# A change to a kernel

A Trainium2 kernel in raw Bass. Each change is traced through the code before it is run; then its result is given, and at the end why.

## The inputs

From the reference program:

~~~python
kernel_name = 'mk_gnn_resnorm_d4_gnn_r64_7b1b7d'
~~~

The reference program's inputs, by name, type and shape:

~~~text
x: float32 [50000, 128]
src: int32 [12500]
dst: int32 [12500]
edge_attr_128: float32 [12500, 128]
edge_weight: float32 [12500]
L0_gnn_W_conv: float32 [128, 128]
L0_gnn_b_conv: float32 [128]
L0_gnn_W_aggr: float32 [256, 128]
L0_gnn_b_aggr: float32 [128]
L1_gnn_weight: float32 [128, 128]
L1_gnn_bias: float32 [128]
L2_gnn_u: float32 [1, 128]
L2_gnn_W1: float32 [256, 128]
L2_gnn_b1: float32 [128]
L2_gnn_g1: float32 [128]
L2_gnn_be1: float32 [128]
L2_gnn_W2: float32 [256, 128]
L2_gnn_b2: float32 [128]
L2_gnn_g2: float32 [128]
L2_gnn_be2: float32 [128]
L3_gnn_W: float32 [128, 128]
L3_gnn_b: float32 [128]
~~~

## The kernel

This version passes the check below. Parts that the changes do not touch are left out, as marked.

~~~python
import numpy as np
import concourse.bass as bass
from concourse import mybir
from contextlib import ExitStack
P = 128
D = 128
G = 7
NODES, EDGES = 50000, 12500
NT = 392
NG = NT // G
NPAD = P * NT
ET = 98
# ... lines 13 to 15 left out
CW = 132
# ... lines 17 to 22 left out
class Step:
    def __init__(self, sem, lead=0, base=0):
        self.sem, self.lead, self.base = sem, lead, base
    def done(self, q):
        return q + (1 + self.lead + self.base)
    def prev(self, q):
        return q + (self.lead + self.base)
    def prev2(self, q):
        return q + (self.lead + self.base - 1)
class Mark:
    def __init__(self, sem, at):
        self.sem, self.at = sem, at
# ... lines 35 to 37 left out
    def __init__(self, sem, per, base=0):
        self.sem, self.per, self.base = sem, per, base
    def at(self, q, j):
        return q * self.per + (self.base * self.per + j)
    def done(self, q):
        return self.at(q, self.per)
    def prev(self, q):
        return self.at(q, 0)
def build(nc, x, xT, edge_attr, dst1, src, weight, W_conv_T, b_conv, W_aggr, b_aggr, W_l1, b_l1,
# ... lines 47 to 52 left out
    with ctx:
# ... lines 54 to 57 left out
        def step(name, lead=0):
            return Step(sem(name), lead)
        def dram(name, shape, dt=f32):
            return nc.dram_tensor(name, shape, dt, kind="Internal").ap()
        def scratch(i):
            return WK[:, i, :].rearrange("p (k f) -> p k f", k=G)
# ... lines 64 to 72 left out
        WK = sb("WK", [P, 12, G * D])
        XM = sb("XM", [P, G, CW])
# ... lines 75 to 97 left out
        MASK = sb("MASK", [P, NT])
# ... lines 99 to 104 left out
        SS1, SD1, R1, SS2, SD2, R2, RM, SS3, SD3, R3, NDD, EM, CS, RW = (small[:, n, :] for n in range(14))
# ... lines 106 to 122 left out
        KP, KS = WK[:, 3, 256:256 + ET], WK[:, 3, 384:384 + ET]
        RR = RCD[:, :]
        LK = WK[:, 6, 0:2 * ET].rearrange("p (t c) -> p t c", c=2)
        ones_t = WK[:, 6, 2 * ET:2 * ET + NT]
        rt = WK[0:1, 6, 0:6 * D].rearrange("a (r f) -> a r f", r=6)
        rest = WK[0:1, 6, 5 * D:6 * D]
        parts = WK[0:1, 2, 512:512 + 3 * D // 2].bitcast(bf16).rearrange("a (r f) -> a r f", r=3)
        GM, GP = WK[:, 7, 0:D + 1], WK[:, 7, 256:256 + D]
        iota_i = WK[:, 5, 0:NT].bitcast(i32)
        iota_h = WK[:, 5, NT:NT + NT // 2].bitcast(f16)
        OHP = WK[:, 10, :].bitcast(f16)[:, 0:4 * P].rearrange("p (a b c) -> p a b c", a=2, b=2)
        OHT = WK[:, 11, :].bitcast(f16)[:, 0:4 * NT].rearrange("p (a b c) -> p a b c", a=2, b=2)
        deg = WK[:, 7, 0:NT]; degout = WK[:, 8, 0:NT]
        cum = WK[:, 7, NT:2 * NT]; posn = WK[:, 8, NT:2 * NT]
        tabs = WK[:, 9, 0:2 * NT].rearrange("p (t c) -> p t c", c=2)
        tri = WK[:, 6, 0:P]
        carried = sem("waits_carried")
        consts = sem("constants_made")
        s_keys, s_wts, s_w32 = sem("keys_loaded"), sem("weights_loaded"), sem("previous_keys_loaded")
        vlink, glink = sem("vector_link"), sem("gpsimd_link")
        def marks(name, n):
            s_ = sem(name)
            return [Mark(s_, m + 1) for m in range(n)]
        (zeros, keys_f, idx_ready, comp_ready, lk_diag, cmask0, hist_out, rowtot, tab_ready, ns_in, ns_ready,
         bn_v1, bn_t1, bn_done1, gr, gr_p, bn_v2, bn_t2, bn_done2) = marks("vector_events", 19)
        (comp_mm, keys_T, lk_mm, rowoff, bn_b1, gr_mm, gr_q, bn_b2) = marks("tensor_events", 8)
        (ns_sq, bn_a1, bn_a2) = marks("scalar_events", 3)
        (cmask, mask1) = marks("gpsimd_events", 2)
        oh, ohmm = step("onehots_built"), step("onehots_counted", 1)
# ... lines 152 to 158 stand in the diff
        ag_st = [sem("agg_stored0"), sem("agg_stored1")]
        bd_l, bd_mm, bd_r, bd_sc = sem("boundary_rows_loaded"), sem("boundary_product"), sem("boundary_rows_ready"), sem("boundary_scattered")
        edge_sems, counted = {}, {}
        def edge_steps(*names):
            out_ = {}
            for k in names:
                if k not in edge_sems:
                    edge_sems[k], counted[k] = sem("edges_" + k), 0
                out_[k] = Step(edge_sems[k], 1 if k in ("raw", "y", "s", "eaT", "T", "z") else 0, counted[k])
                counted[k] += EG
            return out_
        xs = edge_steps("ix", "T", "aT", "mm", "raw", "ys")
        lk = edge_steps("ix")
        s1 = edge_steps("ix", "c", "rc", "nd", "y", "sq", "sqrt", "r", "rw", "x1")
        s2 = edge_steps("ix", "a", "a2", "s", "bn", "ag", "sqrt", "r", "x2", "keep", "eaT", "eaTc", "xT", "xTc", "z1", "zc", "sq", "stat", "em")
        d1 = edge_steps("ix", "T", "aT", "mm", "c", "rc", "nd", "y", "sq", "sqrt", "r", "x1", "a", "s", "bn", "ag", "sqrt2", "r2", "x2")
        s4 = edge_steps("ix", "cp", "T", "aT", "mm", "z")
        h1 = edge_steps("v1", "v", "exp", "t", "s1")
        s5 = edge_steps("v1", "v", "exp", "t", "s1", "s", "bn", "ag", "rw")
        d3 = edge_steps("v1", "v", "exp", "t", "s", "bn", "ag", "u", "u2", "bn2", "ag2", "o")
        lk_use = step("lookup_used", 1)
        gathered = [sem("gathered0"), sem("gathered1")]
        s2_ea = [sem("edge_features0"), sem("edge_features1")]
        bn_v, bn_t, bn_done, bn_b, bn_a = (bn_v1, bn_v2), (bn_t1, bn_t2), (bn_done1, bn_done2), (bn_b1, bn_b2), (bn_a1, bn_a2)
        d1_p, d1_st = sem("d1_sums"), sem("d1_stored")
        d2 = {k: step("d2_" + k, 1 if k in ("z", "T") else 0) for k in ("T", "aT", "mm", "z", "sq", "stat", "em")}
        d2_x, d2_p, d2_st = [sem("d2_x0"), sem("d2_x1")], [sem("d2_p0"), sem("d2_p1")], [sem("d2_stored0"), sem("d2_stored1")]
        p2 = {k: step("p2_" + k, 1 if k in ("t", "o") else 0) for k in ("T", "xT", "neg", "exp", "t", "bn", "ag", "u", "sq", "o")}
        for k in ("mm", "s"):
            p2[k] = Step(p1[k].sem, p1[k].lead, NG + 1)
# ... lines 189 to 195 left out
        def wait(eng, st, value):
            eng.wait_ge(st.sem if isinstance(st, (Step, Chain)) else st, value)
        def hold(eng):
            eng.sem_inc(carried, 1)
        def over(t):
            return t.unsqueeze(1).broadcast_to([P, G, D])
        def span(q):
            return bass.ds(q * G, G)
# ... lines 204 to 210 left out
        def _(sp):
# ... lines 212 to 224 left out
            def p1_load(q, u):
                wait(sp, p1["mm"], p1["mm"].prev2(q))
                sp.dma_start(WK[:, u, :], xT[bass.ds(q, 1), :, :].rearrange("a p c -> p (a c)")).then_inc(p1_x[u], 16)
            def p1_store(q, u):
                wait(sp, p1["x2"], p1["x2"].done(q))
                sp.dma_start(x2_dram[bass.ds(q, 1), :, :].rearrange("a p c -> p (a c)"), WK[:, 4 + u, :]).then_inc(p1_st[u], 16)
            def table_view(n, q, width):
                return table[n].rearrange("(t p) w -> p t w", p=P)[:, span(q), 0:width]
# ... lines 233 to 252 left out
            for n in range(4):
                sp.dma_start(x2_dram[NG + n, :, :].rearrange("p (k f) -> p k f", k=G), XM[:, :, 0:D]).then_inc(zgroup, 16)
# ... lines 255 to 258 left out
            def keys_load(q, u):
                wait(sp, eq_built, eq_built.prev2(q))
# ... lines 261 to 286 left out
            with sp.Fori(0, EG // 2) as i:
                for u in (0, 1):
                    q = i * 2 + u
                    wait(sp, s2["eaT"], s2["eaT"].prev2(q))
                    sp.dma_start(scratch(10 + u), edge_attr.rearrange("(t p) f -> p t f", p=P)[:, span(q), :]).then_inc(s2_ea[u], 16)
# ... lines 292 to 294 left out
            wait(sp, p1["gram"], p1["gram"].prev(NG))
            for u in (0, 1):
                sp.wait_ge(p1_x[u], 16 * (NG // 2 + 1))
            def d1_load(q):
                wait(sp, d1["s"], d1["s"].prev(q))
                sp.dma_start(XM[:, :, :], table_view(0, q, CW)).then_inc(d1_p, 16)
                sp.dma_start(scratch(1), table_view(1, q, D)).then_inc(d1_p, 16)
            def loop_f(q, i, u, more):
# ... lines 303 to 305 left out
                wait(sp, d1["x2"], d1["x2"].done(q))
# ... lines 307 to 312 left out
            def d2_load(q, u):
                wait(sp, d2["T"], d2["T"].prev2(q))
                sp.dma_start(WK[:, u, :], xd_dram[bass.ds(q, 1), :, :].rearrange("a p c -> p (a c)")).then_inc(d2_x[u], 16)
                wait(sp, d2["z"], d2["z"].prev2(q))
                sp.dma_start(scratch(3 + u), table_view(2, q, D)).then_inc(d2_p[u], 16)
            def loop_g(q, i, u, more):
                if more:
                    d2_load(q + 1, 1 - u)
                wait(sp, d2["z"], d2["z"].done(q))
# ... lines 322 to 324 left out
            def p2_load(q, u):
                wait(sp, p2["t"], p2["t"].prev2(q))
                sp.dma_start(WK[:, u, :], x2_dram[bass.ds(q, 1), :, :].rearrange("a p c -> p (a c)")).then_inc(p2_x[u], 16)
            def p2_store(q, u):
                wait(sp, p2["o"], p2["o"].done(q))
                sp.dma_start(out.rearrange("(p t) f -> p t f", p=P)[:, span(q), :], GS[:, u, :, 0:D]).then_inc(p2_st[u], 16)
# ... lines 331 to 334 left out
            wait(sp, d2["stat"], d2["stat"].prev(EG))
# ... lines 336 to 339 left out
            wait(sp, p2["t"], p2["t"].done(0))
# ... lines 341 to 373 left out
        def _(pool):
# ... lines 375 to 383 left out
            def gather_group(q, u, ix, index, rows_of, width):
                hold(pool)
                pool.tensor_copy(IX[:, u, :], index[:, span(q)]).then_inc(ix.sem, 1)
# ... lines 387 to 392 left out
            with pool.Fori(0, EG // 2) as i:
                for u in (0, 1):
                    q = i * 2 + u
                    wait(pool, xs["raw"], xs["raw"].prev2(q))
                    wait(pool, xs["T"], xs["T"].prev2(q))
                    gather_group(q, u, xs["ix"], SRCI, x, D)
# ... lines 399 to 402 left out
            pool.affine_select(out=MASK[:, :], in_=MASK[:, :], compare_op=ALU.is_gt, fill=0.0,
                               base=NODES, pattern=[[-1, NT]], channel_multiplier=-NT).then_inc(mask1.sem, 1)
            pool.wait_ge(tab_stored, 16)
            with pool.Fori(0, EG // 2) as i:
                for u in (0, 1):
                    q = i * 2 + u
                    wait(pool, lk_use, lk_use.prev2(q))
# ... lines 410 to 417 left out
            with pool.Fori(0, EG // 2) as i:
                for u in (0, 1):
                    q = i * 2 + u
                    wait(pool, s1["y"], s1["y"].prev2(q))
                    gather_group(q, u, s1["ix"], POSI, table[0], CW)
            scatter_boundary(1, D)
            with pool.Fori(0, EG // 2) as i:
                for u in (0, 1):
                    q = i * 2 + u
                    wait(pool, s2["s"], s2["s"].prev2(q))
                    gather_group(q, u, s2["ix"], POSI, table[1], D)
            wait(pool, s2["s"], s2["s"].prev(EG))
            with pool.Fori(0, EG // 2) as i:
                for u in (0, 1):
                    q = i * 2 + u
                    wait(pool, d1["T"], d1["T"].prev2(q))
                    gather_group(q, u, d1["ix"], DSTI, x, D)
                    bn_done1.passed(pool)
                    wait(pool, h1["s1"], h1["s1"].prev(q))
                    pool.tensor_tensor(scratch(9), Z[:, span(q), :], over(bn1B[:, 0, :]), ALU.mult).then_inc(h1["v1"].sem, 1)
# ... lines 438 to 441 left out
            with pool.Fori(0, EG // 2) as i:
                for u in (0, 1):
                    q = i * 2 + u
                    wait(pool, s4["z"], s4["z"].prev2(q))
                    gather_group(q, u, s4["ix"], POSI, table[2], D)
            def p2_add(q, u):
                wait(pool, p2["exp"], p2["exp"].done(q))
                pool.tensor_tensor(scratch(3), scratch(3), scratch(u), ALU.add).then_inc(p2["t"].sem, 1)
            wait(pool, s4["z"], s4["z"].prev(EG))
            pool.sem_inc(p2["t"].sem, 1)
# ... lines 452 to 454 left out
            with pool.Fori(0, EG // 2) as i:
                for u in (0, 1):
                    q = i * 2 + u
                    wait(pool, s5["s1"], s5["s1"].prev(q))
                    pool.tensor_tensor(scratch(9), Z[:, span(q), :], over(bn2B[:, 0, :]), ALU.mult).then_inc(s5["v1"].sem, 1)
# ... lines 460 to 463 left out
            with pool.Fori(0, EG // 2) as i:
                for u in (0, 1):
# ... lines 466 to 474 left out
                    pool.tensor_tensor(XM[:, :, 0:D], XM[:, :, 0:D], scratch(8), ALU.add).then_inc(d3["u2"].sem, 1)
# ... lines 476 to 484 left out
        def _(pe):
# ... lines 486 to 490 left out
            for st in (ohmm, p1["mm"], s2["eaT"], xs["T"], d2["T"]):
                pe.sem_inc(st.sem, 1)
# ... lines 493 to 506 left out
            with pe.Fori(0, EG // 2) as i:
                for u in (0, 1):
                    q = i * 2 + u
                    wait(pe, gathered[u], i * (16 * G) + (0 * 8 * G * EG + 16 * G))
                    wait(pe, xs["aT"], xs["aT"].prev(q))
                    for k in range(G):
                        last = pe.transpose(pYt[:, k, :], GS[:, u, k, 0:D], ident[:, :])
                    last.then_inc(xs["T"].sem, 1)
# ... lines 515 to 521 left out
                    wait(pe, xs["ys"], xs["ys"].prev(q))
                    wait(pe, xs["aT"], xs["aT"].done(q))
# ... lines 524 to 526 left out
                    last.then_inc(xs["mm"].sem, 1)
# ... lines 528 to 532 left out
            def p1_mm(q, h, u, to=pX, by_turns=False):
                wait(pe, p1_x[u], h * 16 + 16)
                wait(pe, p1["s"], p1["s"].prev2(q) if by_turns else p1["s"].prev(q))
# ... lines 536 to 538 left out
                last.then_inc(p1["mm"].sem, 1)
            def p1_gram(q):
                wait(pe, p1["xm"], p1["xm"].done(q))
                for k in range(G):
                    last = mm(acc[:, 0, 0:D + 1], XM[:, k, 0:D], XM[:, k, 0:D + 1], start=False, stop=False, skip_group_check=True)
                last.then_inc(p1["gram"].sem, 1)
# ... lines 545 to 600 left out
            def loop_e(q, i, u, more):
                wait(pe, s2["eaTc"], s2["eaTc"].done(q))
                wait(pe, s2["x2"], s2["x2"].done(q))
# ... lines 604 to 644 left out
                last.then_inc(d1["mm"].sem, 1)
# ... lines 646 to 657 left out
            def g_transpose(q, h, u):
                wait(pe, d2_x[u], h * 16 + 16)
                wait(pe, d2["z"], d2["z"].prev(q))
                for k in range(G):
                    last = pe.transpose(pXt[:, k, :], scratch(u)[:, k, :], ident[:, :])
                last.then_inc(d2["T"].sem, 1)
                wait(pe, s4["aT"], s4["aT"].prev(q))
                wait(pe, s4["cp"], s4["cp"].done(q))
                for k in range(G):
                    last = pe.transpose(pYt[:, k, :], scratch(M)[:, k, :], ident[:, :])
                last.then_inc(s4["T"].sem, 1)
            def loop_g(q, i, u, more):
                wait(pe, d2["aT"], d2["aT"].done(q))
                for k in range(G):
                    last = mm(pXt[:, k, :], scratch(2)[:, k, :], w2a[:, :], start=True, stop=True)
                last.then_inc(d2["mm"].sem, 1)
                wait(pe, s4["z"], s4["z"].prev(q))
                wait(pe, s4["aT"], s4["aT"].done(q))
                for k in range(G):
                    last = mm(pZt[:, k, :], scratch(WAT)[:, k, :], w2a[:, :], start=True, stop=True)
                last.then_inc(s4["mm"].sem, 1)
                if more:
                    g_transpose(q + 1, i + u, 1 - u)
                wait(pe, d2["em"], d2["em"].done(q))
                wait(pe, d2["sq"], d2["sq"].done(q))
# ... lines 683 to 685 left out
                last.then_inc(d2["stat"].sem, 1)
# ... lines 687 to 696 left out
            def p2_transpose(q, h, u):
                wait(pe, p2_x[u], h * 16 + 16)
                wait(pe, p2["xT"], p2["xT"].prev(q))
                for k in range(G):
                    last = pe.transpose(pXt[:, k, :], scratch(u)[:, k, :], ident[:, :])
                last.then_inc(p2["T"].sem, 1)
            def p2_product(q):
                wait(pe, p2["s"], p2["s"].prev(q))
                wait(pe, p2["xT"], p2["xT"].done(q))
# ... lines 706 to 708 left out
                last.then_inc(p2["mm"].sem, 1)
            def p2_group(q, h, u):
                p2_product(q + 2)
                p2_transpose(q + 3, h, u)
            pe.wait_ge(bias_l, 32)
            p2_transpose(0, 0, 0)
            p2_product(0)
            p2_transpose(1, 0, 1)
            p2_product(1)
            p2_transpose(2, 1, 0)
            def loop_h(q, i, u, more):
                agg_sums(3, q)
                if more:
                    p2_group(q + 1, i + 2, u)
                agg_product(3, q, w3)
            p2_group(0, 1, 1)
            each_group(pe, loop_h)
            boundary(3, D)
            with pe.Fori(0, EG // 2) as i:
                for u in (0, 1):
                    q = i * 2 + u
                    for n in range(3):
                        r = (q * 3) + (EG + n)
                        p2_group(r, i * 3 + (EG // 2 + (3 * u + n + 3) // 2), (u + n + 1) % 2)
        @block.scalar
        def _(act):
            A = act.activation
            def square_sums(src_t, junk, ss, st):
                for k in range(G):
# ... lines 738 to 743 stand in the diff
                hold(act)
                square_sums(tiles(of), scratch(2 + u), SS1, p1["sq"])
                wait(act, p1["sq"], p1["sq"].done(q))
                wait(act, p1["r"], p1["r"].prev(q))
                hold(act)
                A(SD1, SS1, ACT.Sqrt, bias=eps_ln[:, 0:1], scale=1.0 / D).then_inc(p1["sqrt"].sem, 1)
            def p1_second(q, u):
                wait(act, p1["gram"], p1["gram"].prev(q))
                wait(act, p1["sqrt2"], p1["sqrt2"].prev(q))
                wait(act, p1["s"], p1["s"].done(q))
                hold(act)
                square_sums(scratch(2 + u), XM, SS2, p1["sq2"])
                wait(act, p1["sq2"], p1["sq2"].done(q))
# ... lines 757 to 762 stand in the diff
                hold(act)
                A(scratch(EQF), EQ[:, span(q), :], ACT.Copy).then_inc(ag["eqf"].sem, 1)
            def agg_sums(n, q):
                a = q + n * EG
                wait(act, ag["mmP"], ag["mmP"].prev(a))
                wait(act, ag["mmT"], ag["mmT"].done(a))
                hold(act)
                A(scratch(WAT), pYt, ACT.Copy).then_inc(ag["aT"].sem, 1)
            def agg_rows(n, q, i, u):
                a = q + n * EG
                wait(act, ag_st[u], (i + n * (EG // 2)) * 16)
                wait(act, ag["mmP"], ag["mmP"].done(a))
                if n == 0:
                    wait(act, ag["cnt"], ag["cnt"].done(a))
                hold(act)
                A(PT[:, u, :, 0:D], pZt, ACT.Copy).then_inc(ag["p"].sem, 1)
# ... lines 779 to 785 stand in the diff
                    q = i * 2 + u
                    wait(act, gathered[u], i * (16 * G) + (0 * 8 * G * EG + 16 * G))
                    hold(act)
                    A(Z[:, span(q), :], GS[:, u, :, 0:D], ACT.Copy).then_inc(xs["raw"].sem, 1)
                    wait(act, xs["mm"], xs["mm"].prev(q))
                    wait(act, xs["T"], xs["T"].done(q))
                    hold(act)
                    A(scratch(WAT), pYt, ACT.Copy).then_inc(xs["aT"].sem, 1)
                    wait(act, xs["mm"], xs["mm"].done(q))
                    hold(act)
                    A(YS[:, span(q), :], pZt, ACT.Copy).then_inc(xs["ys"].sem, 1)
            comp_ready.passed(act)
            act.wait_ge(tab_stored, 16)
            p1_first(0, 0)
            with act.Fori(0, EG // 2) as i:
                for u in (0, 1):
                    q = i * 2 + u
                    p1_first(q + 1, 1 - u, (pY, pX)[u])
                    p1_second(q, u)
            ns_in.passed(act)
            A(NS[:, :], RR, ACT.Sqrt).then_inc(ns_sq.sem, 1)
            ns_ready.passed(act)
            def loop_c(q, i, u, more):
                if more:
                    p1_second(q + (EG + 1), 1 - u)
                agg_sums(0, q)
                if more:
                    wait(act, ag["cnt"], ag["cnt"].done(q))
                    agg_eq(0, q + 1)
# ... lines 815 to 821 left out
            def s1_degree(q):
                wait(act, s1["y"], s1["y"].prev(q))
                wait(act, s1["rc"], s1["rc"].done(q))
                hold(act)
                A(ND[:, span(q)], RC[:, span(q)], ACT.Sqrt).then_inc(s1["nd"].sem, 1)
            def s1_norm(q):
                wait(act, ag["mmT"], ag["mmT"].prev(q + EG))
                wait(act, s1["y"], s1["y"].done(q))
                hold(act)
                for k in range(G):
                    last = A(scratch(M)[:, k, :], YS[:, bass.ds(q * G + k, 1), :].rearrange("p a f -> p (a f)"), ACT.Square, accum_out=SS3[:, k:k + 1])
                last.then_inc(s1["sq"].sem, 1)
                wait(act, s1["r"], s1["r"].prev(q))
                wait(act, s1["sq"], s1["sq"].done(q))
                hold(act)
                A(SD3, SS3, ACT.Sqrt, bias=eps_ln[:, 0:1], scale=1.0 / D).then_inc(s1["sqrt"].sem, 1)
# ... lines 838 to 854 left out
            def s2_first(q):
# ... lines 856 to 858 left out
                A(SD3, MVS[:, :, 1], ACT.Sqrt, bias=eps_ln[:, 0:1], scale=1.0).then_inc(s2["sqrt"].sem, 1)
# ... lines 860 to 862 left out
                A(scratch(AT2), pYt, ACT.Copy).then_inc(s2["eaTc"].sem, 1)
            def loop_e(q, i, u, more):
                wait(act, s2["x2"], s2["x2"].done(q))
                hold(act)
                A(YS[:, span(q), :], scratch(M), ACT.Copy).then_inc(s2["keep"].sem, 1)
                wait(act, s2["xT"], s2["xT"].done(q))
                hold(act)
                A(scratch(WAT), pYt, ACT.Copy).then_inc(s2["xTc"].sem, 1)
# ... lines 871 to 875 left out
                A(Z[:, span(q), :], pZt, ACT.Copy).then_inc(s2["zc"].sem, 1)
                A(scratch(EQF), pZt, ACT.Square).then_inc(s2["sq"].sem, 1)
# ... lines 878 to 885 left out
            A(rt[:, 3, :], rt[:, 2, :], ACT.Sqrt).then_inc(bn_a[0].sem, 1)
            bn_done[0].passed(act)
            def f_first(q):
                agg_eq(2, q)
                wait(act, h1["s1"], h1["s1"].prev(q))
                wait(act, h1["v"], h1["v"].done(q))
                hold(act)
                A(scratch(10), scratch(9), ACT.Exp).then_inc(h1["exp"].sem, 1)
                A(sc[:, 6:7], eps_ln[:, 0:1], ACT.Sqrt)
            def d1_copy(q):
# ... lines 896 to 898 left out
                A(scratch(2), pXt, ACT.Copy).then_inc(d1["aT"].sem, 1)
            def loop_f(q, i, u, more):
# ... lines 901 to 903 left out
                A(NDD, RCD[:, span(q)], ACT.Sqrt).then_inc(d1["nd"].sem, 1)
# ... lines 905 to 909 left out
                A(SD3, SS3, ACT.Sqrt, bias=eps_ln[:, 0:1], scale=1.0 / D).then_inc(d1["sqrt"].sem, 1)
# ... lines 911 to 917 left out
                A(SD2, MVS[:, :, 1], ACT.Sqrt, bias=eps_ln[:, 0:1], scale=1.0).then_inc(d1["sqrt2"].sem, 1)
# ... lines 919 to 923 left out
            def g_keep(q):
                wait(act, s4["T"], s4["T"].prev(q))
                hold(act)
                A(scratch(M), YS[:, span(q), :], ACT.Copy).then_inc(s4["cp"].sem, 1)
            def g_copy(q):
                wait(act, d2["mm"], d2["mm"].prev(q))
                wait(act, d2["T"], d2["T"].done(q))
                hold(act)
                A(scratch(2), pXt, ACT.Copy).then_inc(d2["aT"].sem, 1)
                wait(act, s4["mm"], s4["mm"].prev(q))
                wait(act, s4["T"], s4["T"].done(q))
                hold(act)
                A(scratch(WAT), pYt, ACT.Copy).then_inc(s4["aT"].sem, 1)
            def loop_g(q, i, u, more):
                if more:
                    g_keep(q + 1)
                wait(act, d2["stat"], d2["stat"].prev(q))
                wait(act, d2["z"], d2["z"].done(q))
                hold(act)
                A(scratch(EQF), scratch(5 if u == 0 else 10), ACT.Square).then_inc(d2["sq"].sem, 1)
# ... lines 944 to 949 left out
            A(rt[:, 3, :], rt[:, 2, :], ACT.Sqrt).then_inc(bn_a[0].sem, 1)
            bn_done[1].passed(act)
            def p2_copy(q):
                wait(act, p2["mm"], p2["mm"].prev(q))
                wait(act, p2["T"], p2["T"].done(q))
                hold(act)
                A(scratch(2), pXt, ACT.Copy).then_inc(p2["xT"].sem, 1)
            def p2_exp(q):
                wait(act, p2["s"], p2["s"].prev(q))
                wait(act, p2["mm"], p2["mm"].done(q))
                hold(act)
                A(scratch(3), pWt, ACT.Relu, scale=-1.0).then_inc(p2["neg"].sem, 1)
                wait(act, p2["neg"], p2["neg"].done(q))
                hold(act)
                A(scratch(3), scratch(3), ACT.Exp, scale=-1.0).then_inc(p2["exp"].sem, 1)
            def p2_square(q, h, u):
                wait(act, p2_st[u], h * 16)
                wait(act, inv, inv.done(q))
                wait(act, p2["u"], p2["u"].done(q))
                hold(act)
                for k in range(G):
                    last = A(GS[:, u, k, 0:D], scratch(10 + u)[:, k, :], ACT.Square, bias=NB[:, G + k:G + k + 1], scale=1.0,
                             accum_out=SS1[:, k:k + 1])
                last.then_inc(p2["sq"].sem, 1)
            def norm_rows(out_, rows_, n, st):
                for k in range(G):
                    last = A(out_(k), rows_(k), ACT.Identity, bias=NB[:, n * G + k:n * G + k + 1], scale=RS[:, n * G + k:n * G + k + 1])
                last.then_inc(st.sem, 1)
            def p2_out(q, u):
                wait(act, p2["sq"], p2["sq"].done(q))
                wait(act, inv, inv.done(q + 1))
                hold(act)
                norm_rows(lambda k: GS[:, u, k, 0:D], lambda k: scratch(10 + u)[:, k, :], 2, p2["o"])
# ... lines 983 to 987 left out
            def s5_exp(q):
# ... lines 989 to 991 left out
                A(XM[:, :, 0:D], scratch(9), ACT.Exp).then_inc(s5["exp"].sem, 1)
# ... lines 993 to 1018 left out
                p2_out(r, v)
            def d3_out(q):
                wait(act, inv, inv.done(q * 3 + (EG + 2) + 1))
                hold(act)
                norm_rows(lambda k: YS[:, bass.ds(q * G + k, 1), :].rearrange("p a f -> p (a f)"), lambda k: XM[:, k, 0:D], 3, d3["o"])
            def d3_exp(q):
                wait(act, d3["u"], d3["u"].prev(q))
                wait(act, d3["v"], d3["v"].done(q))
                hold(act)
                A(scratch(9), scratch(7), ACT.Exp).then_inc(d3["exp"].sem, 1)
            def loop_i(q, i, u, more):
                i_step(q, i, u, 2)
                if more:
                    i_step(q + 1, i + u, 1 - u, 0)
                    i_step(q + 1, i + u, 1 - u, 1, lambda: d3_exp(q + 1), lambda: d3_out(q))
                else:
                    d3_out(q)
            i_step(0, 0, 0, 0)
            i_step(0, 0, 0, 1, lambda: d3_exp(0))
            each_group(act, loop_i)
        @block.vector
        def _(dve):
            chain = [0]
            def link(ins):
                chain[0] += 1
                ins.then_inc(vlink, 1)
                dve.wait_ge(vlink, chain[0])
            ts, tt, stt = dve.tensor_scalar, dve.tensor_tensor, dve.scalar_tensor_tensor
            def row(t, q, k):
# ... lines 1048 to 1054 stand in the diff
            dve.memset(MV[:, :, :, :], 0.0)
            dve.memset(eps_ln[:, :], LN_EPS)
            dve.memset(ZH[:, :], 0.0)
            dve.memset(PT[:, :, :, :], 0.0)
            dve.memset(ones_t, 1.0)
            dve.memset(Cmat[:, :], 0.0)
            dve.memset(XM[:, :, :], 0.0).then_inc(zeros.sem, 1)
            zeros.passed(dve)
            dve.wait_ge(s_keys, 64)
            dve.tensor_copy(kt[:, 0:3, :], kti[:, 0:3, :]).then_inc(keys_f.sem, 1)
            dve.wait_ge(consts, 4)
            dve.tensor_copy(iota_h, iota_i)
            dve.tensor_copy(sc[:, 1:2], sc[:, 0:1].bitcast(i32))
            keys_T.passed(dve)
            dve.tensor_copy(KD[:, :], pZ[:, 0:ET])
            dve.tensor_copy(KP, pZ[:, ET:2 * ET])
            dve.tensor_copy(KS, pZ[:, 2 * ET:3 * ET])
            link(dve.tensor_copy(WE[:, :], pZ[:, 3 * ET:4 * ET]))
            dve.tensor_copy(SRCI[:, :], KS)
            dve.tensor_copy(DSTI[:, :], KD[:, :]).then_inc(idx_ready.sem, 1)
            for key, p_, t_ in ((KD[:, :], PD, TD), (KS, PS_, TS_)):
                link(ts(p_, key, -(NT - 1) / 2.0, 1.0 / NT, ALU.add, ALU.mult))
                link(ts(p_, p_, ROUND, None, ALU.add))
                link(ts(p_, p_, -ROUND, None, ALU.add))
                link(stt(out=t_, in0=p_, scalar=-float(NT), in1=key, op0=ALU.mult, op1=ALU.add))
            link(ts(REAL[:, :], KD[:, :], float(NODES), None, ALU.is_lt))
            link(tt(REP[:, :], KD[:, :], KP, ALU.not_equal))
            link(tt(REP[:, :], REP[:, :], REAL[:, :], ALU.mult))
            link(ts(RC[:, :], REP[:, :], -NOWHERE, NOWHERE, ALU.mult, ALU.add))
            link(tt(RC[:, :], RC[:, :], KD[:, :], ALU.add))
            dve.tensor_copy(OUTI[:, :], RC[:, :])
            dve.wait_ge(s_wts, 16 * 19)
            def split(row_):
                link(dve.tensor_copy(parts[:, 0, :], row_))
                link(tt(rest, row_, parts[:, 0, :], ALU.subtract))
                link(dve.tensor_copy(parts[:, 1, :], rest))
                link(tt(rest, rest, parts[:, 1, :], ALU.subtract))
                link(dve.tensor_copy(parts[:, 2, :], rest))
            def centre(w, rows_, scratch_col):
                link(dve.tensor_reduce(scratch_col, w, axis=AX.X, op=ALU.add))
                link(ts(scratch_col, scratch_col, 1.0 / D, None, ALU.mult))
                link(ts(w, w, scratch_col, None, ALU.subtract))
            link(tt(wM[:, :], wM[:, :], ident[:, :], ALU.add))
# ... lines 1098 to 1101 left out
            link(tt(b0row, pY[0:1, 0:D], rows[:, 6, :], ALU.add))
            centre(b0row, 1, sc[0:1, 2:3])
            link(ts(cB[:, :], blB[:, :], 0.0, None, ALU.max))
# ... lines 1105 to 1108 left out
            link(ts(wk_b[0:ET, 0:ET], ident[0:ET, 0:ET], kt[:, 0, P - 1:P], None, ALU.mult))
            dve.sem_inc(lk_diag.sem, 1)
            lk_mm.passed(dve)
            ts(Cmat[0:ET, :], pY[0:ET, 512:512 + ET], kt[:, 0, 0:1], None, ALU.is_equal).then_inc(cmask0.sem, 1)
            link(ts(wk_a[0:ET, 0:P], kt[:, 0, :], kt[:, 0, P - 1:P], None, ALU.is_equal))
            link(dve.tensor_reduce(sc[0:ET, 2:3], wk_a[0:ET, 0:P], axis=AX.X, op=ALU.add))
            link(ts(sc[0:ET, 3:4], sc[0:ET, 2:3], float(P), None, ALU.is_ge))
            link(ts(sc[0:ET, 4:5], kt[:, 1, 0:1], kt[:, 0, P - 1:P], None, ALU.is_equal))
            link(tt(sc[0:ET, 3:4], sc[0:ET, 3:4], sc[0:ET, 4:5], ALU.mult))
            link(tt(sc[0:ET, 1:2], sc[0:ET, 1:2], sc[0:ET, 2:3], ALU.subtract))
            link(stt(out=sc[0:ET, 1:2], in0=sc[0:ET, 3:4], scalar=NOWHERE, in1=sc[0:ET, 1:2], op0=ALU.mult, op1=ALU.add))
            link(dve.tensor_copy(REPI[0:ET, :], sc[0:ET, 1:2]))
            with dve.Fori(0, EG // 2) as i:
                for u in (0, 1):
                    q = i * 2 + u
                    for k in range(G):
                        t = q * G + k
                        v = (u * G + k) % 2
                        wait(dve, ohmm, ohmm.prev2(t))
                        ts(OHP[:, v, 0, :], iota_h[:, 0:P], PD[:, bass.ds(t, 1)], None, ALU.is_equal)
                        ts(OHT[:, v, 0, :], iota_h[:, 0:NT], TD[:, bass.ds(t, 1)], None, ALU.is_equal)
                        ts(OHP[:, v, 1, :], iota_h[:, 0:P], PS_[:, bass.ds(t, 1)], None, ALU.is_equal)
                        ts(OHT[:, v, 1, :], iota_h[:, 0:NT], TS_[:, bass.ds(t, 1)], None, ALU.is_equal).then_inc(oh.sem, 1)
            wait(dve, ohmm, ohmm.prev(ET + 1))
            wait(dve, xs["ys"], xs["ys"].prev(EG))
            dve.tensor_copy(degout, acc[:, 1, 0:NT])
            link(dve.tensor_copy(deg, acc[:, 0, 0:NT]))
            dve.sem_inc(hist_out.sem, 1)
            link(dve.tensor_tensor_scan(cum, ones_t, deg, 0.0, ALU.mult, ALU.add))
            dve.sem_inc(rowtot.sem, 1)
            rowoff.passed(dve)
            link(dve.tensor_copy(sc[:, 5:6], pY[:, 0:1]))
            link(tt(posn, cum, deg, ALU.subtract))
            link(ts(posn, posn, sc[:, 5:6], None, ALU.add))
            link(ts(MASK[:, :], deg, 0.0, None, ALU.is_equal))
            link(ts(cum, posn, -1.0, float(ZERO_ROW), ALU.mult, ALU.add))
            link(tt(cum, cum, MASK[:, :], ALU.mult))
            dve.tensor_copy(tabs[:, :, 0], degout)
            link(tt(tabs[:, :, 1], posn, cum, ALU.add))
            dve.sem_inc(tab_ready.sem, 1)
            mask1.passed(dve)
            def invert(st, q, r, sd, after):
                wait(dve, after, after.done(q))
                dve.reciprocal(r, sd).then_inc(st.sem, 1)
            def p1_first(q, u, of=pX):
                wait(dve, p1["s"], p1["s"].prev(q))
                invert(p1["r"], q, R1, SD1, p1["sqrt"])
                wait(dve, p1["r"], p1["r"].done(q))
                for k in range(G):
                    last = stt(out=scratch(2 + u)[:, k, :], in0=tiles(of)[:, k, :], scalar=R1[:, k:k + 1], in1=cB[:, :],
# ... lines 1159 to 1178 stand in the diff
                p1_first(q + (n * EG + 1), 1 - u)
            def boundary(n, width):
                dve.wait_ge(bd_mm, n + 1)
                tt(LR[0:ET, 0:width], LR[0:ET, 0:width], pZ[0:ET, 0:width], ALU.add).then_inc(bd_r, 1)
            p1_first(0, 0)
            with dve.Fori(0, EG // 2) as i:
                for u in (0, 1):
                    q = i * 2 + u
                    wait(dve, gathered[u], i * (16 * G) + (1 * 8 * G * EG + 16 * G))
                    hold(dve)
                    dve.tensor_copy(LK[:, span(q), :], GS[:, u, :, 0:2]).then_inc(lk_use.sem, 1)
                    wait(dve, rk_l[u], i * 16 + 16)
                    for k in range(G):
                        last = ts(row(EQ, q, k), WK[:, 10 + u, k * P:(k + 1) * P].bitcast(i32), col(KD, q, k), None, ALU.is_equal)
                    last.then_inc(eq_built.sem, 1)
                    p1_first(q + 1, 1 - u, (pY, pX)[u])
                    p1_this(0, q, i, u)
            wait(dve, eq_built, eq_built.prev(EG))
            wait(dve, lk_use, lk_use.prev(EG))
            dve.memset(EQ[:, ET - 1, LASTROWS:P], 0.0)
            dve.tensor_copy(POSI[:, :], LK[:, :, 1])
            link(ts(RR, LK[:, :, 0], 1.0, None, ALU.max))
            link(dve.reciprocal(RR, RR))
            dve.sem_inc(ns_in.sem, 1)
            ns_sq.passed(dve)
            dve.sem_inc(ns_ready.sem, 1)
            with dve.Fori(0, EG // 2) as i:
# ... lines 1206 to 1212 stand in the diff
                    last.then_inc(ag["m"].sem, 1)
# ... lines 1214 to 1219 stand in the diff
                    q = i * 2 + u
                    wait(dve, gathered[u], i * (16 * G) + (2 * 8 * G * EG + 16 * G))
                    ts(CS, GS[:, u, :, D], 1.0, None, ALU.max).then_inc(s1["c"].sem, 1)
                    wait(dve, s1["c"], s1["c"].done(q))
                    hold(dve)
                    dve.reciprocal(RC[:, span(q)], CS).then_inc(s1["rc"].sem, 1)
                    p1_this(2, q, i, u)
                    wait(dve, s1["nd"], s1["nd"].done(q))
                    for k in range(G):
                        last = stt(out=row(YS, q, k), in0=GS[:, u, k, 0:D], scalar=col(ND, q, k), in1=row(YS, q, k),
                                   op0=ALU.mult, op1=ALU.add)
                    last.then_inc(s1["y"].sem, 1)
                    p1_next(2, q, u)
                    wait(dve, ag["m"], ag["m"].prev(q + EG))
                    invert(s1["r"], q, R3, SD3, s1["sqrt"])
                    wait(dve, s1["r"], s1["r"].done(q))
                    tt(RW, R3, NS[:, span(q)], ALU.mult).then_inc(s1["rw"].sem, 1)
                    wait(dve, s1["rw"], s1["rw"].done(q))
                    for k in range(G):
                        last = ts(scratch(M)[:, k, :], row(YS, q, k), RW[:, k:k + 1], None, ALU.mult)
                    last.then_inc(ag["m"].sem, 1)
                    wait(dve, ag["m"], ag["m"].done(q + EG))
                    for k in range(G):
                        last = ts(row(YS, q, k), row(YS, q, k), R3[:, k:k + 1], None, ALU.mult)
                    last.then_inc(s1["x1"].sem, 1)
            boundary(1, D)
            def moments(st_bn, rows_, n):
                for k in range(G):
# ... lines 1248 to 1258 left out
            def inverse_roots(c, a, b, *after):
# ... lines 1260 to 1272 left out
                for st, value in after:
                    wait(dve, st, value)
                then(ts(v, mv[:, cols, 1], LN_EPS, None, ALU.add))
                if b > 2:
                    then(ts(RV[:, use[2]], SS1, 1.0 / D, LN_EPS, ALU.mult, ALU.add))
                then(ts(bits, v.bitcast(i32), 1, None, ALU.logical_shift_right))
                then(ts(bits, bits, -1.0, SEED, ALU.mult, ALU.add))
                for _ in range(NEWTON):
                    then(tt(t, y, y, ALU.mult))
                    then(stt(out=t, in0=t, scalar=-0.5, in1=v, op0=ALU.mult, op1=ALU.mult))
                    then(stt(out=y, in0=t, scalar=1.5, in1=y, op0=ALU.add, op1=ALU.mult))
                if b > 2:
                    then(tt(NB[:, use[2]], NB[:, use[1]], RS[:, use[2]], ALU.mult))
# ... lines 1286 to 1288 left out
            def norm(out_, rows_, mean, r, st):
                for k in range(G):
                    last = ts(out_[:, k, :], rows_(k), mean[:, k, 0:1], r[:, k:k + 1], ALU.subtract, ALU.mult)
                last.then_inc(st.sem, 1)
            with dve.Fori(0, EG // 2) as i:
                for u in (0, 1):
# ... lines 1295 to 1301 left out
                    stt(out=GS[:, u, :, 0:D], in0=GS[:, u, :, 0:D], scalar=0.0, in1=YS[:, span(q), :],
# ... lines 1303 to 1311 left out
                    norm(scratch(M), lambda k: GS[:, u, k, 0:D], MVS, R3, s2["x2"])
                    wait(dve, s2["stat"], s2["stat"].prev(q))
                    wait(dve, s2["x2"], s2["x2"].done(q))
                    hold(dve)
                    dve.tensor_copy(EM, REAL[:, span(q)]).then_inc(s2["em"].sem, 1)
                    dve.sem_inc(s2["s"].sem, 1)
                    p1_next(3, q, u)
            def batch_norm(n, sums, count, b, gamma, beta, to):
                link(ts(rt[:, 0:2, :], sums, 1.0 / count, None, ALU.mult))
                link(tt(rt[:, 2, :], rt[:, 0, :], rt[:, 0, :], ALU.mult))
                link(tt(rt[:, 2, :], rt[:, 1, :], rt[:, 2, :], ALU.subtract))
                link(ts(rt[:, 2, :], rt[:, 2, :], 0.0, BN_EPS, ALU.max, ALU.add))
# ... lines 1324 to 1326 left out
                link(tt(bnrow[:, 0, :], rt[:, 4, :], gamma, ALU.mult))
                link(tt(rt[:, 0, :], rt[:, 0, :], b, ALU.add))
                link(tt(rt[:, 0, :], b, rt[:, 0, :], ALU.subtract))
                link(tt(rt[:, 0, :], rt[:, 0, :], bnrow[:, 0, :], ALU.mult))
                link(tt(bnrow[:, 1, :], rt[:, 0, :], beta, ALU.add))
# ... lines 1332 to 1335 left out
            wait(dve, p1["s"], p1["s"].prev(NG + 1))
            batch_norm(1, acc[0:1, 1, 0:2 * D].rearrange("a (r f) -> a r f", r=2), EDGES, rows[:, 0, :], rows[:, 1, :], rows[:, 2, :], bn1B[:, :, :])
            dve.sem_inc(bn_done[0].sem, 1)
            with dve.Fori(0, EG // 2) as i:
                for u in (0, 1):
                    q = i * 2 + u
                    wait(dve, h1["exp"], h1["exp"].done(q))
                    ts(scratch(10), scratch(10), 1.0, -1.0, ALU.min, ALU.add).then_inc(h1["t"].sem, 1)
                    wait(dve, ag["mmT"], ag["mmT"].prev(q + 2 * EG))
                    wait(dve, h1["t"], h1["t"].done(q))
                    stt(out=scratch(M), in0=scratch(9), scalar=0.0, in1=scratch(10), op0=ALU.max, op1=ALU.add).then_inc(h1["s1"].sem, 1)
                    wait(dve, h1["s1"], h1["s1"].done(q))
                    dve.sem_inc(ag["m"].sem, 1)
                    wait(dve, d1_p, q * 32 + 32)
                    ts(CS, XM[:, :, D], 1.0, None, ALU.max).then_inc(d1["c"].sem, 1)
                    wait(dve, d1["c"], d1["c"].done(q))
                    hold(dve)
                    dve.reciprocal(RCD[:, span(q)], CS).then_inc(d1["rc"].sem, 1)
                    wait(dve, d1["nd"], d1["nd"].done(q))
                    wait(dve, d1["x2"], d1["x2"].prev(q))
                    wait(dve, d1["mm"], d1["mm"].done(q))
                    for k in range(G):
                        last = stt(out=scratch(4)[:, k, :], in0=XM[:, k, 0:D], scalar=NDD[:, k:k + 1], in1=pXt[:, k, :], op0=ALU.mult, op1=ALU.add)
# ... lines 1359 to 1364 left out
                    for k in range(G):
                        last = ts(scratch(4)[:, k, :], scratch(4)[:, k, :], R3[:, k:k + 1], None, ALU.mult)
# ... lines 1367 to 1371 left out
                    invert(d1["r2"], q, R2, SD2, d1["sqrt2"])
                    wait(dve, d1_st, q * 16)
                    wait(dve, d1["r2"], d1["r2"].done(q))
                    norm(scratch(3), lambda k: scratch(4)[:, k, :], MVS, R2, d1["x2"])
            boundary(2, D)
            with dve.Fori(0, EG // 2) as i:
                for u in (0, 1):
# ... lines 1379 to 1382 left out
                    wait(dve, d2["mm"], d2["mm"].done(q))
                    for k in range(G):
                        last = stt(out=zslot[:, k, :], in0=scratch(3 + u)[:, k, :], scalar=col(RCD, q, k), in1=pXt[:, k, :], op0=ALU.mult, op1=ALU.add)
                    last.then_inc(d2["z"].sem, 1)
                    wait(dve, d2["stat"], d2["stat"].prev(q))
                    hold(dve)
                    dve.tensor_copy(EM, REP[:, span(q)]).then_inc(d2["em"].sem, 1)
                    wait(dve, gathered[u], i * (16 * G) + (5 * 8 * G * EG + 16 * G))
                    wait(dve, s4["mm"], s4["mm"].done(q))
                    for k in range(G):
                        last = stt(out=row(Z, q, k), in0=GS[:, u, k, 0:D], scalar=col(RC, q, k), in1=pZt[:, k, :], op0=ALU.mult, op1=ALU.add)
                    last.then_inc(s4["z"].sem, 1)
            wait(dve, p1["gram"], p1["gram"].prev(NG))
            wait(dve, s4["T"], s4["T"].prev(EG))
# ... lines 1397 to 1399 left out
            link(tt(GP, pX[:, 0:D], w2a[:, :], ALU.mult))
            dve.sem_inc(gr_p.sem, 1)
            gr_q.passed(dve)
            wait(dve, d2["stat"], d2["stat"].prev(EG))
            link(dve.tensor_copy(rt[:, 0:2, :], acc[0:1, 1, 0:2 * D].rearrange("a (r f) -> a r f", r=2)))
            link(tt(rt[:, 0, :], rt[:, 0, :], pX[0:1, 512:512 + D], ALU.add))
            link(tt(rt[:, 1, :], rt[:, 1, :], pY[0:1, 0:D], ALU.add))
            batch_norm(2, rt[:, 0:2, :], NODES, rows[:, 3, :], rows[:, 4, :], rows[:, 5, :], bn2B[:, :, :])
            link(tt(w2s[:, :], w2a[:, :], bn2B[:, 0, :], ALU.mult))
            split(bnrow[:, 1, :])
            dve.sem_inc(bn_done[0].sem, 1)
            def p2_first(q, u, beside=()):
                steps = list(beside) + [lambda: None] * 2
                wait(dve, p2["t"], p2["t"].done(q))
                stt(out=scratch(4 + u), in0=pWt, scalar=0.0, in1=scratch(3), op0=ALU.max, op1=ALU.add).then_inc(p2["s"].sem, 1)
                steps[0]()
                wait(dve, p2["s"], p2["s"].done(q))
                moments(p2["bn"], lambda k: scratch(4 + u)[:, k, :], 1)
                steps[1]()
                mean_var(p2["bn"], p2["ag"], q, 1)
                for step_ in steps[2:]:
                    step_()
            def p2_last(q, u):
                wait(dve, p2["o"], p2["o"].prev2(q))
# ... lines 1424 to 1426 left out
                last.then_inc(p2["u"].sem, 1)
            def p2_roots(q, a, b, *after):
                inverse_roots(q + 1, a, b, (p2["sq"], p2["sq"].done(q)), (p2["ag"], p2["ag"].done(q + 1)),
                              (p2["o"], p2["o"].prev(q)), (p2["u"], p2["u"].done(q)), *after)
            p2_first(0, 0)
            inverse_roots(0, 1, 2, (p2["ag"], p2["ag"].done(0)))
            with dve.Fori(0, EG // 2) as i:
                for u in (0, 1):
                    q = i * 2 + u
                    p2_last(q, u)
                    def elu_low():
                        wait(dve, s5["exp"], s5["exp"].done(q))
                        stt(out=XM[:, :, 0:D], in0=XM[:, :, 0:D], scalar=1.0, in1=YS[:, span(q), :], op0=ALU.min, op1=ALU.add).then_inc(s5["t"].sem, 1)
                    def elu_high():
                        wait(dve, s5["t"], s5["t"].done(q))
                        stt(out=XM[:, :, 0:D], in0=scratch(9), scalar=0.0, in1=XM[:, :, 0:D], op0=ALU.max, op1=ALU.add).then_inc(s5["s1"].sem, 1)
                    def elu_stats():
                        wait(dve, s5["s1"], s5["s1"].done(q))
                        stats(s5["bn"], s5["ag"], q, lambda k: XM[:, k, 0:D], 0)
                    p2_first(q + 1, 1 - u, (elu_low, elu_high, elu_stats))
                    p2_roots(q, 0, 3, (s5["ag"], s5["ag"].done(q)))
                    tt(RW, RS[:, 0:G], WE[:, span(q)], ALU.mult).then_inc(s5["rw"].sem, 1)
                    wait(dve, ag["mmT"], ag["mmT"].prev(q + 3 * EG))
                    wait(dve, s5["rw"], s5["rw"].done(q))
                    norm(scratch(M), lambda k: XM[:, k, 0:D], MVS, RW, ag["m"])
# ... lines 1452 to 1454 left out
            with dve.Fori(0, EG // 2) as i:
                for u in (0, 1):
# ... lines 1457 to 1474 left out
                    for k in range(G):
                        last = stt(out=XM[:, k, 0:D], in0=scratch(9)[:, k, :], scalar=RS[:, k:k + 1], in1=b3B[:, :], op0=ALU.mult, op1=ALU.add)
                    last.then_inc(d3["u"].sem, 1)
                    p2_last(r + 2, u)
                    def sum_moments():
                        wait(dve, d3["u2"], d3["u2"].done(q))
                        moments(d3["bn2"], lambda k: XM[:, k, 0:D], 3)
# ... lines 1482 to 1516 left out
~~~

## The check

Each version is built for the chip and then run in the instruction-level simulator with its race detector on. The run must end, and the outputs must be finite and agree with the reference within bounds. A version can fail by a data race, a semaphore race, a deadlock, NaN or inf, wrong values, a read of memory that it has not written, or a refusal by the build. The simulator fills memory that was never written with NaN and refuses most reads of bytes that still belong to an earlier tile.

## Change 1, to the kernel above

~~~diff
--- before.py
+++ after.py
@@ -152,7 +152,7 @@
         zgroup = sem("zero_group_stored")
         tab_stored = sem("lookup_stored")
         rk_l, eq_built = [sem("rowkeys0"), sem("rowkeys1")], step("eq_built", 1)
-        p1 = {k: step("p1_" + k, 1 if k in ("mm", "xm") else 0) for k in
+        p1 = {k: step("p1_" + k, 1 if k in ("mm", "xm", "x2") else 0) for k in
               ("mm", "sq", "sqrt", "r", "s", "sq2", "sqrt2", "r2", "rm", "x2", "xm", "gram")}
         p1_x, p1_st = [sem("nodes_x0"), sem("nodes_x1")], [sem("p1_stored0"), sem("p1_stored1")]
         ag = {k: step("agg_" + k) for k in ("eqf", "m", "mmT", "aT", "mmP", "p", "cnt")}
@@ -738,6 +738,7 @@
                     last = A(junk[:, k, 0:D], src_t[:, k, :], ACT.Square, accum_out=ss[:, k:k + 1])
                 last.then_inc(st.sem, 1)
             def p1_first(q, u, of=pX):
+                wait(act, p1["x2"], p1["x2"].prev2(q))
                 wait(act, p1["xm"], p1["xm"].prev2(q))
                 wait(act, p1["sqrt"], p1["sqrt"].prev(q))
                 wait(act, p1["mm"], p1["mm"].done(q))
@@ -757,6 +758,11 @@
                 wait(act, p1["r2"], p1["r2"].prev(q))
                 hold(act)
                 A(SD2, SS2, ACT.Sqrt, bias=eps_ln[:, 0:1], scale=1.0 / D).then_inc(p1["sqrt2"].sem, 1)
+                wait(act, p1["rm"], p1["rm"].done(q))
+                hold(act)
+                for k in range(G):
+                    last = A(XM[:, k, 0:D], scratch(2 + u)[:, k, :], ACT.Copy, scale=RM[:, k:k + 1])
+                last.then_inc(p1["xm"].sem, 1)
             def agg_eq(n, q):
                 a = q + n * EG
                 wait(act, ag["mmT"], ag["mmT"].prev(a))
@@ -779,7 +785,7 @@
             def agg(n, q, i, u):
                 agg_sums(n, q)
                 agg_rows(n, q, i, u)
-            for st in (xs["raw"], p2["o"]):
+            for st in (xs["raw"], p2["o"], p1["xm"]):
                 act.sem_inc(st.sem, 1)
             with act.Fori(0, EG // 2) as i:
                 for u in (0, 1):
@@ -1048,7 +1054,7 @@
                 return t[:, bass.ds(q * G + k, 1), :].rearrange("p a f -> p (a f)")
             def col(t, q, k):
                 return t[:, bass.ds(q * G + k, 1)]
-            for st in (lk_use, eq_built, p1["xm"], s1["y"], s2["s"], s4["z"], d2["z"]):
+            for st in (lk_use, eq_built, p1["x2"], s1["y"], s2["s"], s4["z"], d2["z"]):
                 dve.sem_inc(st.sem, 1)
             dve.memset(ones[:, :], 1.0)
             dve.memset(ones3[:, :], 1.0)
@@ -1159,20 +1165,15 @@
                                op0=ALU.mult, op1=ALU.add)
                 last.then_inc(p1["s"].sem, 1)
             def p1_second(q, h, u):
-                wait(dve, p1["xm"], p1["xm"].prev(q))
                 invert(p1["r2"], q, R2, SD2, p1["sqrt2"])
                 wait(dve, p1_st[u], h * 16)
                 wait(dve, p1["r2"], p1["r2"].done(q))
-                tt(RM, R2, MASK[:, span(q)], ALU.mult).then_inc(p1["rm"].sem, 1)
+                tt(RM, R2, MASK[:, span(q)], ALU.mult)
+                hold(dve)
+                dve.tensor_copy(XM[:, :, D], MASK[:, span(q)]).then_inc(p1["rm"].sem, 1)
                 for k in range(G):
                     last = ts(scratch(4 + u)[:, k, :], scratch(2 + u)[:, k, :], R2[:, k:k + 1], None, ALU.mult)
                 last.then_inc(p1["x2"].sem, 1)
-                wait(dve, p1["rm"], p1["rm"].done(q))
-                hold(dve)
-                dve.tensor_copy(XM[:, :, D], MASK[:, span(q)])
-                for k in range(G):
-                    last = ts(XM[:, k, 0:D], scratch(2 + u)[:, k, :], RM[:, k:k + 1], None, ALU.mult)
-                last.then_inc(p1["xm"].sem, 1)
             def p1_this(n, q, i, u):
                 p1_second(q + n * EG, i + n * (EG // 2), u)
             def p1_next(n, q, u):
@@ -1206,7 +1207,6 @@
                 for u in (0, 1):
                     q = i * 2 + u
                     p1_this(1, q, i, u)
-                    p1_next(1, q, u)
                     wait(dve, ag["mmT"], ag["mmT"].prev(q))
                     for k in range(G):
                         last = ts(scratch(M)[:, k, :], row(Z, q, k), col(NS, q, k), None, ALU.mult)
@@ -1214,6 +1214,7 @@
                     wait(dve, ag_st[u], i * 16)
                     wait(dve, ag["eqf"], ag["eqf"].done(q))
                     dve.tensor_reduce(PT[:, u, :, D], scratch(EQF), axis=AX.X, op=ALU.add).then_inc(ag["cnt"].sem, 1)
+                    p1_next(1, q, u)
             boundary(0, CW)
             with dve.Fori(0, EG // 2) as i:
                 for u in (0, 1):
~~~

### Trace

1. Hunks, in order.
   - `p1` steps: "x2" gets lead 1, so `done(q)` = q+2, `prev(q)` = q+1, `prev2(q)` = q.
   - Scalar `p1_first`: a new wait on x2.prev2.
   - Scalar `p1_second`: after the SD2 root it waits for rm.done(q). It then writes `XM[:, k, 0:D]` from `scratch(2 + u)` scaled by `RM`, and increments xm.
   - Scalar prologue: gains the sem_inc of xm.
   - Vector prologue: drops xm, gains x2.
   - Vector `p1_second`: drops the xm.prev wait and the XM product. The rm increment moves to the copy into column D, and x2 comes last.
   - Vector phase n=1: `p1_next(1, q, u)` moves from after `p1_this` to after the cnt reduce.

2. Semaphore numbers. x2 starts at 0 and Vector adds 1 in its prologue. Group 0 brings it to 2 = done(0), group 1 to 3 = done(1), group 55 to 57 = done(55). Sync's `wait(sp, p1["x2"], p1["x2"].done(q))` goes through the Step, so it moves with the lead. On Scalar prev2(0)=0 and prev2(1)=1 are met by the prologue alone, and prev2(2)=2 means x2(0) has finished. xm keeps lead 1. Its prologue increment and its group increments now both come from Scalar, and no Vector increment of xm is left. PE's `p1_gram(0)` waits for 2, which is prologue plus group 0. The counts agree.

3. Who guards XM now that Vector lost its xm.prev wait? Vector writes column D for group q after `invert(..., p1["sqrt2"])`. Scalar's sqrt2(q) follows `wait(act, p1["gram"], p1["gram"].prev(q))`, and gram(q-1) has by then finished reading columns 0:D+1. The column write is therefore behind PE's read. Scalar's junk squares into XM 0:D pass the same gram wait, and column D is disjoint from 0:D. Scalar's product comes after rm.done(q), which the column copy increments. PE's gram waits for xm.done(q), so both parts of XM are complete when it reads.

4. RM. Vector writes it by `tt(RM, R2, MASK...)` with no increment of its own, and the next Vector instruction, the copy, carries rm. Is RM landed when rm arrives? The Trainium skill's PSUM page says the Vector queue is strict FIFO and engine-attached updates fire on completion. The kernel's k loops also put one increment on the last write. Scalar reads RM after that increment. The overwrite of RM at q+1 is behind sqrt2(q+1), behind gram(q), behind xm(q), the reader. RM is ordered both ways.

5. R2. x2(q-1) reads R2 after rm(q-1) has been signalled, and the reciprocal of q rewrites it. Both are on Vector in one FIFO. In the first phase Scalar issues `p1_first(q + 1)` before `p1_second(q)`, and its new wait prev2(q+1) = x2(q-1) done sits ahead of sqrt2(q). There that wait orders the write of R2 after the read.

6. `scratch(2 + u)`. Readers for q are the Scalar squares, Vector x2(q) and now Scalar xm(q). The next writer is Scalar's junk in p1_first(q+2), which waits for x2.prev2 and xm.prev2, both meaning group q. Vector's s(q+2) follows sqrt(q+2), behind that. Last trip: xm(55) reads scratch(3). In d1 Vector's norm writes scratch(3) after `d1_p`, whose load Sync issues after gram.prev(56), meaning gram(55), meaning xm(55). The new reader is covered at the tail too.

7. Legality. `A(XM..., ACT.Copy, scale=RM[:, k:k + 1])` has SBUF input, SBUF output and an SBUF [P,1] scale. The ScalarE page allows a per-partition pointer scale; the bias stays at its default as in the other Copies. `norm_rows` already passes a pointer scale, with Identity. RM is one of the 14 columns of `small` and was written in step 4. All values come from written bytes, and masked rows give 0.

8. First phase, can the new Scalar wait on rm lock? Trip q=0: Scalar p1_first(1) issues sqrt(1). Vector does lookup, eq, p1_first(1), then p1_second(0). Scalar p1_second(0) needs s(0), issues sqrt2(0), then waits for rm(0). Vector needs sqrt2(0) and `p1_st[0]` at 0, and supplies rm(0). Trip q=7: Scalar needs x2(6) for p1_first(8), already issued by Vector in trip 6. Trip q=13: p1_first(14), p1_second(13), the same shape. This phase drains.

9. Phase n=1 with the move. Scalar `loop_c(q)` opens with p1_second(q+15), which needs s(q+15), now after cnt(q) on Vector. cnt(q) needs eqf(q), made by `agg_eq(0, q + 1)` in Scalar's trip q-1, and `ag_st[u]` from group q-2. m(q) needs mmT(q-1), whose aT belongs to an earlier Scalar trip. Then rm(q+15) comes from Vector's `p1_this(1, q+1)`, the first thing in trip q+1. It needs only sqrt2(q+15), just issued, and an older store. For q=0: s(15) after cnt(0), rm(15) at Vector trip 1. For q=12: s(27), rm(27) at trip 13. At q=13 `more` is false. PE's gram(q+14) must already precede this point because Scalar waited for it there before the change. PE's own loop is left out, but mm(q+16) needs s(q+15), and m(q) only needs mmT(q-1); a cycle would need mm(q+16) issued before mmT(q-1).

10. Phase n=2 is the sharp place. Vector's trip q has rc(q), `p1_this(2, q, ...)`, nd, y(q), `p1_next`, then `invert(s1["r"], ..., s1["sqrt"])`. rm(q+29) comes in trip q+1, after s1 sqrt(q) from Scalar's `s1_norm(q)`. If Scalar issued p1_second(q+29) before s1_norm(q), it would wait for rm while Vector waits for sqrt: a lock. If s1_norm(q) comes first, nothing closes. The Scalar loop is in lines 838 to 854, left out. Vector produces y(q), which s1_norm needs, before s(q+29), which p1_second needs, so printed readiness favours s1_norm first without proving it.

11. Phase n=3. Vector calls `p1_next(3, q, u)` last in the trip, so s(q+43) already stands behind all of trip q. rm(q+43) then needs only the part of trip q+1 ahead of its p1_second, most of which lies in left-out lines 1295 to 1301 and 1303 to 1311. No printed line shows a cycle.

12. Weighing. Every access traced above to XM, RM, scratch(2/3) and x2 is ordered by printed waits, counts match, and values are unchanged in meaning. The riskiest new access is Scalar's product into XM, closed by `wait(act, p1["rm"], p1["rm"].done(q))` together with the gram.prev wait ahead of sqrt2. The remaining risk is a lock in phase n=2 or n=3 from Scalar's unseen order. The forecast is a pass, with deadlock as the main alternative.

Verdict before the run: it passes the check (chance of passing: 72 in 100).

### Result

The version passed the check.

## Why change 1 passed

A near version failed with a data race:

~~~text
RaceCondition: Single-core race (core 0)
WRITE(WK) without proper synchronization with prior op READ(WK) which is DVE instruction #497, but this WRITE is only synchronized with DVE instructions through #496.
Prior Instruction I-6889 : DVE TensorScalarPtr out=[dt.float32@WK_set+3584:[[10752, 128], [1, 128]]] in=[dt.float32@WK_set+1792:[[10752, 128], [1, 128]], dt.float32@small_set+35:[[98, 128], [1, 1]]] op0=AluOpType.mult reverse0=False op1=AluOpType.bypass reverse1=False apply_transpose=False is_tensor_scalar_addr=False is_scalar_tensor_tensor=False is_tensor_tensor_scan=False negate_second_output=False 
[cut]
~~~

From that version to this one:

~~~diff
--- before.py
+++ after.py
@@ -153,5 +153,5 @@
         tab_stored = sem("lookup_stored")
         rk_l, eq_built = [sem("rowkeys0"), sem("rowkeys1")], step("eq_built", 1)
-        p1 = {k: step("p1_" + k, 1 if k in ("mm", "xm") else 0) for k in
+        p1 = {k: step("p1_" + k, 1 if k in ("mm", "xm", "x2") else 0) for k in
               ("mm", "sq", "sqrt", "r", "s", "sq2", "sqrt2", "r2", "rm", "x2", "xm", "gram")}
         p1_x, p1_st = [sem("nodes_x0"), sem("nodes_x1")], [sem("p1_stored0"), sem("p1_stored1")]
@@ -739,4 +739,5 @@
                 last.then_inc(st.sem, 1)
             def p1_first(q, u, of=pX):
+                wait(act, p1["x2"], p1["x2"].prev2(q))
                 wait(act, p1["xm"], p1["xm"].prev2(q))
                 wait(act, p1["sqrt"], p1["sqrt"].prev(q))
@@ -1054,5 +1055,5 @@
             def col(t, q, k):
                 return t[:, bass.ds(q * G + k, 1)]
-            for st in (lk_use, eq_built, s1["y"], s2["s"], s4["z"], d2["z"]):
+            for st in (lk_use, eq_built, p1["x2"], s1["y"], s2["s"], s4["z"], d2["z"]):
                 dve.sem_inc(st.sem, 1)
             dve.memset(ones[:, :], 1.0)
~~~

The weak place is the reuse of `scratch(2 + u)`. Before the change Vector signalled xm after its x2 products, so Scalar's `wait(act, p1["xm"], p1["xm"].prev2(q))` covered both readers. Now Scalar signals xm itself, having waited only for rm. Vector signals rm on the column copy, ahead of the seven x2 products. So xm of group q no longer proves that x2 of group q has read the buffer.

The added `wait(act, p1["x2"], p1["x2"].prev2(q))` restores that order before Scalar's squares of group q+2 overwrite it. With lead 1 and one increment in Vector's prologue, the wait passes trivially for groups 0 and 1; group 2 needs x2 of group 0.

The near version lacks these three pieces. Its message names a Vector read at `WK_set+1792`, which is 2 × 896, slot 2, with scale `small_set+35`, row 5, R2, and output at 3584, slot 4. That is the k=0 x2 product. It is #497, and the later write is synchronized only through #496, likely the copy that carries rm. The writing instruction is cut; it is likely Scalar's square into `scratch(2 + u)`. The rule, that a write needs an order after the earlier read, comes from the message.

The trace in hindsight. The forecast was right. Step 6 decided it: it lists x2 as a reader of `scratch(2 + u)` and closes the reuse with the x2.prev2 wait, the very order that the near version lacks. Step 2's count holds on a recount: 1 + 56 = 57, equal to done(55).



Steps 9 to 11 rested partly on left-out lines: PE's loop, Scalar's loop in phase n=2, and Vector's opening lines in phase n=3. The pass settles their open doubt: no lock arises there in the simulated run. Step 4's claim that RM has landed when rm arrives also drew no report from the race detector; whether the chip agrees was not run.

To carry over. When the last reader's signal moves from one engine to another, list every reader of the reused buffer and check that the writer's waits still cover each one, with prologue increments matching any changed lead.
